# Sharing the FP4 rounding between the Vector engine and GpSimd, folding the layer-norm centering into neighbouring instructions, and reordering the finish schedule

A Trainium2 kernel in raw Bass, reviewed for correctness before it was run.

## The reference

~~~python
import numpy as np
import jax
import jax.numpy as jnp
def _softmax(x, axis=-1):
    return jax.nn.softmax(x, axis=axis)
def _gelu(x):
    return jax.nn.gelu(x, approximate=True)
def _silu(x):
    return jax.nn.silu(x)
def _sigmoid(x):
    return jax.nn.sigmoid(x)
def _layernorm(x, axis=-1, eps=1e-05):
    m = jnp.mean(x, axis=axis, keepdims=True)
    v = jnp.var(x, axis=axis, keepdims=True)
    return (x - m) / jnp.sqrt(v + eps)
def _scatter_add(tgt, idx, src, axis=0):
    return tgt.at[idx].add(src)
def _segment_sum(src, seg, n):
    return jax.ops.segment_sum(src, seg, n)
kernel_name = 'mk_seq_postln_d1_jaxref_r8_98d79b'
def setup_inputs(seed: int=0):
    np.random.seed(seed)
    _w = jnp.asarray
    def _L0_attn_setup():
        import jax, jax.numpy as jnp
        import numpy as np
        NUM_HEADS = 16
        def _sinusoid_rel_pos(seq_len, dim):
            pos = jnp.arange(seq_len - 1, -1, -1, dtype=jnp.float32)
            inv_freq = 1.0 / 10000.0 ** (jnp.arange(0, dim, 2, dtype=jnp.float32) / dim)
            ang = pos[:, None] * inv_freq[None, :]
            return jnp.concatenate([jnp.sin(ang), jnp.cos(ang)], axis=-1)
        def _rel_shift(x):
            B, H, S, L = x.shape
            x = jnp.pad(x, ((0, 0), (0, 0), (0, 0), (1, 0)))
            x = x.reshape(B, H, L + 1, S)
            return x[:, :, 1:S + 1, :]
        key = jax.random.key(seed)
        ks = jax.random.split(key, 8)
        B, S, C = (2, 256, 128)
        Dk, Dv, H = (128, 128, NUM_HEADS)
        dk = Dk // H
        scale = 0.02
        return {'x': jax.random.normal(ks[0], (B, S, C), dtype=jnp.float32), 'Wq': jax.random.normal(ks[1], (C, Dk), dtype=jnp.float32) * scale, 'Wk': jax.random.normal(ks[2], (C, Dk), dtype=jnp.float32) * scale, 'Wv': jax.random.normal(ks[3], (C, Dv), dtype=jnp.float32) * scale, 'u': jax.random.normal(ks[4], (H, dk), dtype=jnp.float32) * scale, 'v': jax.random.normal(ks[5], (H, dk), dtype=jnp.float32) * scale, 'Wo': jax.random.normal(ks[6], (Dv, C), dtype=jnp.float32) * scale, 'bo': jnp.zeros((C,), dtype=jnp.float32)}
    _L0_attn_in = _L0_attn_setup()
    def _L0_ffn_setup():
        import jax, jax.numpy as jnp
        import numpy as np
        BLOCK = 16
        _GRID = jnp.array([0.0, 0.5, 1.0, 1.5, 2.0, 3.0, 4.0, 6.0], dtype=jnp.float32)
        _MID = jnp.array([0.25, 0.75, 1.25, 1.75, 2.5, 3.5, 5.0], dtype=jnp.float32)
        def fp4_quant_dequant(x):
            shape = x.shape
            xb = x.reshape(shape[:-1] + (shape[-1] // BLOCK, BLOCK))
            scale = jnp.max(jnp.abs(xb), axis=-1, keepdims=True) / 6.0
            scale = jnp.maximum(scale, jnp.float32(1e-12))
            xn = xb / scale
            idx = jnp.searchsorted(_MID, jnp.abs(xn))
            q = _GRID[idx] * jnp.sign(xn) * scale
            return q.reshape(shape)
        def fp4_linear(x, w):
            xq = fp4_quant_dequant(x)
            wq = fp4_quant_dequant(w)
            return jnp.einsum('bsk,nk->bsn', xq, wq)
        key = jax.random.key(seed)
        k1, k2, k3, k4 = jax.random.split(key, 4)
        H, I = (128, 352)
        x = jax.random.normal(k1, (4, 512, H), dtype=jnp.float32)
        w_gate = jax.random.normal(k2, (I, H), dtype=jnp.float32) * 0.02
        w_up = jax.random.normal(k3, (I, H), dtype=jnp.float32) * 0.02
        w_down = jax.random.normal(k4, (H, I), dtype=jnp.float32) * 0.02
        return {'x': x, 'w_gate': w_gate, 'w_up': w_up, 'w_down': w_down}
    _L0_ffn_in = _L0_ffn_setup()
    _d = {'L0_attn_x': _L0_attn_in['x'], 'L0_attn_Wq': _L0_attn_in['Wq'], 'L0_attn_Wk': _L0_attn_in['Wk'], 'L0_attn_Wv': _L0_attn_in['Wv'], 'L0_attn_u': _L0_attn_in['u'], 'L0_attn_v': _L0_attn_in['v'], 'L0_attn_Wo': _L0_attn_in['Wo'], 'L0_attn_bo': _L0_attn_in['bo'], 'L0_ffn_w_gate': _L0_ffn_in['w_gate'], 'L0_ffn_w_up': _L0_ffn_in['w_up'], 'L0_ffn_w_down': _L0_ffn_in['w_down']}
    _x0 = _d['L0_attn_x']
    _d['L0_attn_x'] = jax.random.normal(jax.random.fold_in(jax.random.key(seed), 1), (1, 2048, 128), dtype=_x0.dtype)
    del _x0
    return _d
def reference(L0_attn_x, L0_attn_Wq, L0_attn_Wk, L0_attn_Wv, L0_attn_u, L0_attn_v, L0_attn_Wo, L0_attn_bo, L0_ffn_w_gate, L0_ffn_w_up, L0_ffn_w_down):
    def _L0_attn_ref(x, Wq, Wk, Wv, u, v, Wo, bo):
        import jax, jax.numpy as jnp
        import numpy as np
        NUM_HEADS = 16
        def _sinusoid_rel_pos(seq_len, dim):
            pos = jnp.arange(seq_len - 1, -1, -1, dtype=jnp.float32)
            inv_freq = 1.0 / 10000.0 ** (jnp.arange(0, dim, 2, dtype=jnp.float32) / dim)
            ang = pos[:, None] * inv_freq[None, :]
            return jnp.concatenate([jnp.sin(ang), jnp.cos(ang)], axis=-1)
        def _rel_shift(x):
            B, H, S, L = x.shape
            x = jnp.pad(x, ((0, 0), (0, 0), (0, 0), (1, 0)))
            x = x.reshape(B, H, L + 1, S)
            return x[:, :, 1:S + 1, :]
        B, S, C = x.shape
        H = NUM_HEADS
        dk = Wq.shape[1] // H
        dv = Wv.shape[1] // H
        Q = (x @ Wq).reshape(B, S, H, dk).transpose(0, 2, 1, 3)
        K = (x @ Wk).reshape(B, S, H, dk).transpose(0, 2, 1, 3)
        V = (x @ Wv).reshape(B, S, H, dv).transpose(0, 2, 1, 3)
        r = _sinusoid_rel_pos(S, dk)
        term1 = jnp.einsum('bhqd,bhkd->bhqk', Q, K)
        term2 = jnp.einsum('bhqd,kd->bhqk', Q, r)
        term3 = jnp.einsum('hd,bhkd->bhk', u, K)[:, :, None, :]
        term4 = jnp.einsum('hd,kd->hk', v, r)[None, :, None, :]
        scores = (term1 + term3 + _rel_shift(term2 + term4)) / jnp.sqrt(jnp.asarray(dk, dtype=x.dtype))
        attn = jax.nn.softmax(scores, axis=-1)
        out = jnp.einsum('bhqk,bhkd->bqhd', attn, V).reshape(B, S, H * dv)
        return out @ Wo + bo
    def _L0_ffn_ref(x, w_gate, w_up, w_down):
        import jax, jax.numpy as jnp
        import numpy as np
        BLOCK = 16
        _GRID = jnp.array([0.0, 0.5, 1.0, 1.5, 2.0, 3.0, 4.0, 6.0], dtype=jnp.float32)
        _MID = jnp.array([0.25, 0.75, 1.25, 1.75, 2.5, 3.5, 5.0], dtype=jnp.float32)
        def fp4_quant_dequant(x):
            shape = x.shape
            xb = x.reshape(shape[:-1] + (shape[-1] // BLOCK, BLOCK))
            scale = jnp.max(jnp.abs(xb), axis=-1, keepdims=True) / 6.0
            scale = jnp.maximum(scale, jnp.float32(1e-12))
            xn = xb / scale
            idx = jnp.searchsorted(_MID, jnp.abs(xn))
            q = _GRID[idx] * jnp.sign(xn) * scale
            return q.reshape(shape)
        def fp4_linear(x, w):
            xq = fp4_quant_dequant(x)
            wq = fp4_quant_dequant(w)
            return jnp.einsum('bsk,nk->bsn', xq, wq)
        gate = fp4_linear(x, w_gate)
        y = fp4_linear(x, w_up)
        h = jax.nn.silu(gate) * y
        return fp4_linear(h, w_down)
    x = L0_attn_x
    x = _layernorm(x + _L0_attn_ref(x, L0_attn_Wq, L0_attn_Wk, L0_attn_Wv, L0_attn_u, L0_attn_v, L0_attn_Wo, L0_attn_bo), axis=-1)
    x = _layernorm(x + _L0_ffn_ref(x, L0_ffn_w_gate, L0_ffn_w_up, L0_ffn_w_down), axis=-1)
    return x
_drawn_inputs = setup_inputs
def setup_inputs(seed=0):
    import zlib
    import numpy as np
    out = dict(_drawn_inputs(seed))
    spreads = {'L0_attn_bo': (0.0, 0.1)}
    factors = {'L0_attn_Wq': 8.0,
     'L0_attn_Wk': 8.0,
     'L0_attn_Wv': 8.0,
     'L0_attn_u': 8.0,
     'L0_attn_v': 8.0,
     'L0_attn_Wo': 8.0,
     'L0_ffn_w_gate': 5.563,
     'L0_ffn_w_up': 5.313,
     'L0_ffn_w_down': 5.314}
    for name, (base, spread) in spreads.items():
        noise = np.random.default_rng([zlib.crc32(name.encode()), seed]).standard_normal(out[name].shape)
        drawn = base * np.exp(spread * noise) if base else spread * noise
        out[name] = jnp.asarray(drawn.astype(out[name].dtype))
    for name, factor in factors.items():
        out[name] = (out[name] * factor).astype(out[name].dtype)
    return out
~~~

## The kernel before

This version passed the check below.

Parts that the change does not touch are left out, as marked.

~~~python
from contextlib import ExitStack
import numpy as np
import concourse.bass as bass
from concourse import mybir
ALU = mybir.AluOpType
ACT = mybir.ActivationFunctionType
AX = mybir.AxisListType
F32 = mybir.dt.float32
BF16 = mybir.dt.bfloat16
S, C, H = 2048, 128, 16
DK = C // H
T = S // 128
INNER = 352
SCALE = float(DK) ** -0.5
NEG = -1.0e30
LN_EPS = 1e-5
COMBOS = 6
TYPE_ROWS = COMBOS * DK
SCORE_ROWS = 2 * TYPE_ROWS
SHIFT_ROW = SCORE_ROWS
STACK_ROWS = SHIFT_ROW + 2
Q_RUNS = [(0, 0, 3), (3, 1, 2), (5, 2, 1)]
K_RUNS = [(0, 3), (3, 2), (5, 1)]
STACK_DMAS = 4 * len(Q_RUNS) + 2 * len(K_RUNS)
RING = 3
STEPS = T + 1
LEAD = STEPS + 2
ALL_STEPS = H * STEPS
BODY = RING * STEPS
TURNS = 4
SLOTS = 2
STRIP_DIAGONAL = 128
ECOLS = 512
# ... lines 34 to 56 left out
QU, RA, KK = range(3)
MIDS_C = 2.0 ** 22 + 1
HALF_GRID = 1.5 * 2.0 ** 22
TIE_DOWN = 1.0 - 2.0 ** -22
BLK = 16
CH = [(0, 128), (128, 128), (256, 96)]
W_COLS = 2 * 3 * 128 + INNER
def blocks(ap):
    return ap.rearrange("p (n b) -> p n b", b=BLK)
def wide(ap, n):
    shape = list(ap.shape)
    return ap.rearrange("p (n o) -> p n o", o=1).to_broadcast([shape[0], shape[1], n])
class Fp4:
    def __init__(self, sb, name, width):
        nb = width // BLK
        self.top = sb(name + "_top", [128, nb], F32)
        self.scl = sb(name + "_scl", [128, nb], F32)
        self.inv = sb(name + "_inv", [128, nb], F32)
        self.a = sb(name + "_a", [128, width], F32)
        self.low = sb(name + "_low", [128, width], F32)
        self.high = sb(name + "_high", [128, width], F32)
        self.ss = sb(name + "_ss", [128, width], F32)
    def dve(self, dve, link, dst, mag, scaled, signed, signed_count, ready):
        link(dve.tensor_reduce(self.top[:], blocks(mag), AX.X, ALU.max))
        dve.tensor_scalar(self.scl[:], self.top[:], 1.0 / 6.0, 1e-12, ALU.mult, ALU.max).then_inc(scaled[0], 1)
        dve.wait_ge(*scaled)
        link(dve.reciprocal(self.inv[:], self.scl[:]))
        link(dve.tensor_scalar(self.inv[:], self.inv[:], TIE_DOWN, None, ALU.mult))
        link(dve.tensor_tensor(blocks(self.a[:]), blocks(mag), wide(self.inv[:], BLK), ALU.mult))
        link(dve.tensor_scalar(self.low[:], self.a[:], 1.0, HALF_GRID, ALU.min, ALU.add))
        link(dve.tensor_scalar(self.a[:], self.a[:], 1.0, None, ALU.max))
        link(dve.scalar_tensor_tensor(self.high[:], self.a[:], MIDS_C, self.a[:], ALU.mult, ALU.subtract))
        link(dve.scalar_tensor_tensor(self.high[:], self.a[:], MIDS_C, self.high[:], ALU.mult, ALU.subtract))
        link(dve.scalar_tensor_tensor(self.a[:], self.low[:], HALF_GRID + 1, self.high[:], ALU.subtract, ALU.add))
        dve.wait_ge(signed, signed_count)
        dve.tensor_tensor(dst, self.a[:], self.ss[:], ALU.mult).then_inc(ready, 1)
    def pool(self, pool, sgn, scaled, scaled_count, signed):
        pool.wait_ge(scaled, scaled_count)
        pool.tensor_tensor(blocks(self.ss[:]), blocks(sgn), wide(self.scl[:], BLK), ALU.mult).then_inc(signed, 1)
def load_stack(sp, kind, part, rows, qst, kst, r, loaded):
    for v in range(2):
        if kind == KK:
            for first, n in K_RUNS:
                at = first * DK
                sp.dma_start(kst[at:at + n * DK, r, v, :], part[KK, 0:n, rows, 0:S]).then_inc(loaded, 16)
        else:
            ahead = v if kind == RA else 0
            for first, p, n in Q_RUNS:
                at = (TYPE_ROWS if kind == RA else 0) + first * DK
# ... lines 106 to 108 left out
def program(nc, a, out):
    part = nc.dram_tensor("parts", (3, 3, 128, S + 1), BF16, kind="Internal").ap()
    with ExitStack() as ctx:
        def sb(name, shape, dt, scope=ctx):
            return scope.enter_context(nc.sbuf_tensor(name, shape, dt))
        def sem(name):
            return ctx.enter_context(nc.semaphore(name))
        banks = ctx.enter_context(nc.psum_tensor("banks", [128, 8, 512], F32))
# ... lines 117 to 155 left out
        with ExitStack() as pre:
# ... lines 157 to 167 left out
            with nc.Block() as block:
                @block.sync
                def _(sp):
                    sp.dma_start(wq[:], a["L0_attn_Wq"]).then_inc(in_w, 16)
                    sp.dma_start(wqs[:], a["wq_swapped"]).then_inc(in_w, 16)
                    sp.dma_start(wk[:], a["L0_attn_Wk"]).then_inc(in_w, 16)
                    sp.dma_start(bias[:], a["head_bias"]).then_inc(in_w, 16)
                    for c in range(4):
                        end = 512 * c + 512 + (c == 3)
# ... lines 177 to 255 left out
                def _(dve):
                    dve.memset(prt[:, RA, :, S:S + 1], 0.0).then_inc(lo_done[RA], 1)
                    dve.wait_ge(in_w, 64)
                    for c in range(4):
                        at = slice(512 * c, 512 * c + 512)
                        q, qs = banks[:, 3 * (c % 2), :], banks[:, 3 * (c % 2) + 1, :]
                        dve.wait_ge(proj_done, 3 * c + 2)
                        dve.tensor_scalar(val[:, QU, c % 2, :], q, bias[:, 0:1], None, ALU.add).then_inc(whole[QU], 1)
                        dve.wait_ge(in_turn[c], 32)
                        dve.scalar_tensor_tensor(term[:, 0, :], q, bias[:, 1:2], turn[:, 0, at],
                                                 ALU.add, ALU.mult).then_inc(turned, 1)
                        dve.scalar_tensor_tensor(term[:, 1, :], qs, bias[:, 2:3], turn[:, 1, at],
                                                 ALU.add, ALU.mult).then_inc(turned, 1)
                        dve.wait_ge(turned, 2 * c + 2)
                        dve.tensor_tensor(val[:, RA, c % 2, :], term[:, 0, :], term[:, 1, :], ALU.add) \
                            .then_inc(whole[RA], 1)
                        for n in (QU, RA):
# ... lines 273 to 275 left out
                            dve.tensor_tensor(res[:, n, :], val[:, n, c % 2, :], prt[:, n, 0, at],
                                              ALU.subtract).then_inc(res_done[n], 1)
                        dve.wait_ge(mid_done[RA], c + 1)
                        dve.tensor_tensor(prt[:, RA, 2, at], res[:, RA, :], prt[:, RA, 1, at],
                                          ALU.subtract).then_inc(lo_done[RA], 1)
                @block.gpsimd
                def _(pool):
                    pool.memset(strip[:], 0.0).then_inc(strip_clear, 1)
                    for c in range(4):
# ... lines 285 to 288 left out
                        pool.tensor_tensor(res[:, KK, :], val[:, KK, c % 2, :], prt[:, KK, 0, at],
                                           ALU.subtract).then_inc(res_done[KK], 1)
                        for n in (KK, QU):
                            pool.wait_ge(mid_done[n], c + 1)
                            pool.tensor_tensor(prt[:, n, 2, at], res[:, n, :], prt[:, n, 1, at],
                                               ALU.subtract).then_inc(lo_done[n], 1)
        attention(nc, ctx, a, out, banks, masks, eye32, nat, z, nshift, xb, part, xb_in, borow, wguT, wdT,
                  o_raw, zprod, qst, kst, stack_in, urow, strip, no_next, in_rest, fixed_in, until_finish)
def attention(nc, ctx, a, out, banks, masks, eye32, nat, z, nshift, xb, part, xb_in, borow, wguT, wdT,
              o_raw, zprod, qst, kst, stack_in, urow, strip, no_next, in_rest, fixed_in, until_finish):
    eye, m_pb = masks[:, 0, :], masks[:, 1, :]
    def sb(name, shape, dt, scope=ctx):
        return scope.enter_context(nc.sbuf_tensor(name, shape, dt))
    def sem(name):
        return ctx.enter_context(nc.semaphore(name))
# ... lines 304 to 320 left out
    nat_z = sem("nat_z")
    z_sum = sem("z_sum")
    z_done = sem("z_done")
    w_pad = sem("w_pad")
    w_in = sem("w_in")
    w_mag_done = sem("w_mag_done")
    w_sgn_done = sem("w_sgn_done")
    w_scaled = sem("w_scaled")
    w_signed = sem("w_signed")
    w_quant = sem("w_quant")
    w_T = sem("w_T")
    w_chain = sem("w_chain")
    v_zero = sem("v_zero")
    v_staged = sem("v_staged")
    def max_event(P, half):
        return 2 * P + half + 2 * max(0, (P - 1 + half) // STEPS)
    def shift_event(h):
        return 2 * STEPS * (h + 1) + 2 * h + (h < H - 1)
    EVENTS = 2 * STEPS + 2
    MASKS = 2 * T + 8
    def mask_event(G):
        return MASKS * (G // STEPS) + min(2 * (G % STEPS) + 2, 2 * T) + 8 * (G % STEPS == T)
    with ExitStack() as att:
# ... lines 344 to 361 left out
        with nc.Block() as block:
# ... lines 363 to 389 left out
            def _(pe):
# ... lines 391 to 397 left out
                def max_pass(k, P, half):
# ... lines 399 to 406 left out
                    for b in range(2):
# ... lines 408 to 426 left out
                        for n, (dst_ap, lhsT, rhs) in enumerate(todo):
                            ins = pe.matmul(dst_ap, lhsT, rhs, start=(n == 0), stop=(n == len(todo) - 1),
                                            skip_group_check=True)
                    ins.then_inc(max_ready, 1)
                four_eyes = eye.rearrange("p (o c) -> p o c", o=1).to_broadcast([128, 4, 128])
                def scores(k, G, x):
# ... lines 433 to 457 left out
                    for m, (dst_ap, lhsT, rhs) in enumerate(todo):
                        ins = pe.matmul(dst_ap, lhsT, rhs, start=(m == 0), stop=(m == len(todo) - 1),
                                        skip_group_check=True)
                    ins.then_inc(score_ready, 1)
                def values(k, G):
                    h, jb = G // STEPS, G % STEPS
# ... lines 464 to 482 left out
                def step(k, G):
                    P = G + LEAD
# ... lines 485 to 517 left out
                for c, (r0, n) in enumerate(CH):
                    ins = pe.transpose(banks[0:n, 2, 128 * c:128 * c + 128],
                                       w_mag[:, 768 + r0:768 + r0 + n], eye32[:])
                ins.then_inc(w_T, 1)
                values(None, ALL_STEPS - 1)
            @block.scalar
            def _(act):
                def step(k, G):
# ... lines 526 to 528 left out
                    for x in range(4):
                        n = 4 * G + x
                        act.wait_ge(score_ready, val(k, n + 1, 4 * STEPS))
                        act.activation(et[:, g, x, :], piece(n), ACT.Exp, scale=SCALE).then_inc(exp_done, 1)
                act.wait_ge(w_pad, 1)
                for m, w in enumerate(("L0_ffn_w_gate", "L0_ffn_w_up")):
                    for c, (r0, n) in enumerate(CH):
                        at = (3 * m + c) * 128
                        act.dma_start(w_sgn[0:n, at:at + 128], a[w][r0:r0 + n, :]).then_inc(w_in, 16)
                act.dma_start(w_sgn[:, 768:W_COLS], a["L0_ffn_w_down"]).then_inc(w_in, 16)
                act.wait_ge(w_in, 112)
                act.activation(w_mag[:], w_sgn[:], ACT.Abs).then_inc(w_mag_done, 1)
                act.wait_ge(w_mag_done, 1)
                act.activation(w_sgn[:], w_sgn[:], ACT.Sign).then_inc(w_sgn_done, 1)
                for G in range(RING):
                    step(None, G)
# ... lines 545 to 555 left out
            def _(dve):
                def shift_parts(k, h):
# ... lines 558 to 563 left out
                    dve.wait_ge(max_parts, val(k, 4 * h + 1, 4))
                    dve.tensor_tensor(m1[:, 1, :], m1[:, 0, :], zh, ALU.max).then_inc(max_parts, 1)
                    dve.wait_ge(max_parts, val(k, 4 * h + 2, 4))
                    if h >= 1:
                        dve.wait_ge(shift_kept, val(k, h, 1))
                    dve.tensor_scalar(nhl[:, 0, :], m1[:, 1, :], -1.0, None, ALU.mult).then_inc(max_parts, 1)
                    dve.wait_ge(max_parts, val(k, 4 * h + 3, 4))
                    dve.scalar_tensor_tensor(nhl[:, 1, :], m1[:, 1, :], -1.0, nhl[:, 0, :], ALU.mult,
                                             ALU.subtract).then_inc(max_parts, 1)
                def max_step(k, P):
                    h, t = P // STEPS, P % STEPS
                    if t == 0 and h >= 1:
# ... lines 576 to 582 left out
                        dve.tensor_tensor(nshift[:, hh, :].rearrange("p o t -> p (o t)"), nhl[:, 0, :], nhl[:, 1, :],
                                          ALU.add).then_inc(shift_kept, 1)
                    if P >= ALL_STEPS and k is None:
                        return
                    for half in range(2):
                        e = max_event(P, half)
                        dve.wait_ge(max_ready, val(k, e + 1, EVENTS))
                        if t < T and half in (t // 8, (t + 1) // 8):
# ... lines 591 to 595 left out
                            dve.tensor_tensor_reduce(out=masked_scores[:, half, rest], in0=slot(e)[:, rest],
                                                     in1=strip[:, at + rest.start:at + rest.stop], scale=1.0,
                                                     scalar=-3.0e38, op0=ALU.add, op1=ALU.max,
                                                     accum_out=mx[:, half, t:t + 1]).then_inc(max_taken, 1)
                        elif t < T:
                            dve.tensor_reduce(mx[:, half, t:t + 1], slot(e), AX.X, ALU.max).then_inc(max_taken, 1)
                        else:
                            dve.tensor_reduce(mx[:, 2, 8 * half:8 * half + 8],
                                              slot(e).rearrange("p (n c) -> p n c", c=128),
                                              AX.X, ALU.max).then_inc(max_taken, 1)
                    if t == T:
                        shift_parts(k, h)
# ... lines 608 to 620 left out
                for P in range(LEAD):
                    if P == STEPS - 3:
# ... lines 623 to 627 left out
                        dve.tensor_tensor(z[:], z[:], no_next[:].rearrange("p (o t) -> p o t", o=1)
                                          .to_broadcast([128, H, T]), ALU.add).then_inc(z_done, 1)
                        dve.wait_ge(z_done, 1)
                    max_step(None, P)
# ... lines 632 to 635 left out
                        step(k, G)
                for G in range(BODY * TURNS + 2, ALL_STEPS):
                    step(None, G)
                done = [0]
                def link(ins):
                    done[0] += 1
                    ins.then_inc(w_chain, 1)
                    dve.wait_ge(w_chain, done[0])
                dve.wait_ge(w_mag_done, 1)
                w_fp4.dve(dve, link, w_mag[:], w_mag[:], (w_scaled, 1), w_signed, 1, w_quant)
                dve.wait_ge(pv_done, ALL_STEPS)
                dve.tensor_copy(o_raw[:, H - 1, :], pv_bank).then_inc(pv_free, 1)
            @block.gpsimd
            def _(pool):
                pool.memset(w_sgn[:], 0.0).then_inc(w_pad, 1)
                pool.memset(zeros[:], 0.0).then_inc(v_zero, 1)
                pool.memset(vst[:], 0.0).then_inc(v_zero, 1)
                pool.wait_ge(v_zero, 2)
                pool.memset(vst[:, :, :, DK:DK + 1], 1.0).then_inc(v_zero, 1)
# ... lines 655 to 659 left out
                def step(k, G):
                    h, jb = G // STEPS, G % STEPS
                    e = et[:, G % RING, :, :].rearrange("p x c -> p (x c)")
                    if jb < T:
                        pool.wait_ge(exp_done, val(k, 4 * G + jb // 4 + 1, 4 * STEPS))
                        cell = e[0:1, 128 * jb - 1:128 * jb] if jb > 0 else spare[:]
                        pool.tensor_tensor(cell, zeros[0:1, 0:1], zeros[0:1, 0:1], ALU.add).then_inc(masked, 1)
                        tile = e[:, 128 * jb:128 * jb + 128]
                        pool.affine_select(tile, tile, [[1, 128]], ALU.is_ge, 0.0, base=0, channel_multiplier=-1) \
                            .then_inc(masked, 1)
                    else:
                        for x in range(4):
                            four = et[:, G % RING, x, :].rearrange("p (n c) -> p n c", n=4)
                            pool.wait_ge(exp_done, val(k, 4 * G + x + 1, 4 * STEPS))
                            pool.tensor_tensor(four[:, :, 127:128].rearrange("p n c -> p (n c)"), zeros[:], zeros[:],
                                               ALU.add).then_inc(masked, 1)
                            pool.affine_select(four[:, :, 0:127], four[:, :, 0:127], [[0, 4], [-1, 127]],
                                               ALU.is_ge, 0.0, base=-2, channel_multiplier=1).then_inc(masked, 1)
# ... lines 678 to 680 left out
                pool.tensor_tensor(nat[:, :, 0:C], nat[:, :, 0:C],
                                   urow[:].rearrange("p (o c) -> p o c", o=1).to_broadcast([128, T, C]),
                                   ALU.add).then_inc(nat_q, 1)
                pool.wait_ge(nat_q, 1)
                pool.tensor_tensor(zprod, nat[:, :, 0:C], nat[:, :, 2 * C:3 * C], ALU.mult).then_inc(nat_z, 1)
                stage(None, 0)
                stage(None, 1)
                pool.wait_ge(xb_in, 32)
                pool.tensor_tensor(xb[:], xb[:], borow[:].rearrange("p (o c) -> p o c", o=1)
                                   .to_broadcast([128, T, C]), ALU.add)
                step(None, 0)
                with pool.Fori(0, TURNS) as k:
                    for G in range(1, BODY + 1):
                        step(k, G)
                for G in range(BODY * TURNS + 1, ALL_STEPS):
                    step(None, G)
                pool.wait_ge(w_sgn_done, 1)
                w_fp4.pool(pool, w_sgn[:], w_scaled, 1, w_signed)
    until_finish.close()
    finish(nc, ctx, a, out, banks, eye32, nat, z, nshift, xb, o_raw, wguT, wdT)
BT = 4
NB = T // BT
def finish(nc, ctx, a, out, banks, eye32, nat, z, nshift, xb, o_raw, wguT, wdT):
    def sb(name, shape, dt):
        return ctx.enter_context(nc.sbuf_tensor(name, shape, dt))
    def sem(name):
        return ctx.enter_context(nc.semaphore(name))
    BC = BT * C
    HI = 2 * INNER
# ... lines 710 to 726 left out
    h_sgn = sb("h_sgn", [128, 2, HI], F32)
    hq = sb("hq", [128, 2, HI], F32)
    hqT = sb("hqT", [128, 2, BT, 3, 128], F32)
    yo = sb("yo", [128, 2, BC], F32)
    x_fp4 = Fp4(sb, "x_fp4", BC)
    h_fp4 = Fp4(sb, "h_fp4", HI)
    y = [sb(f"y{n}", [128, BC], F32) for n in range(2)]
    square = sb("square", [128, 2, BC], F32)
    total = [sb(f"total{n}", [128, BT], F32) for n in range(2)]
    mean = [sb(f"mean{n}", [128, BT], F32) for n in range(2)]
    var = [sb(f"var{n}", [128, BT], F32) for n in range(2)]
    rstd = [sb(f"rstd{n}", [128, BT], F32) for n in range(2)]
    wo_in = sem("wo_in")
    half_set = sem("half_set")
    o_T = sem("o_T")
    o_even = sem("o_even")
    o_odd = sem("o_odd")
    zs_done = sem("zs_done")
    ez_done = sem("ez_done")
    zv_done = sem("zv_done")
    att_done = sem("att_done")
    att_T = sem("att_T")
    att_copied = sem("att_copied")
    wo_done = sem("wo_done")
    centered = [sem(f"centered{n}") for n in range(2)]
    squared = [sem(f"squared{n}") for n in range(2)]
    veps_done = [sem(f"veps_done{n}") for n in range(2)]
    rstd_done = [sem(f"rstd_done{n}") for n in range(2)]
    bank5_read = sem("bank5_read")
    x1_done = sem("x1_done")
    x_parts = sem("x_parts")
    x_scaled = sem("x_scaled")
    x_signed = sem("x_signed")
    xq_done = sem("xq_done")
    xq_T = sem("xq_T")
    xq_copied = sem("xq_copied")
    gu_done = sem("gu_done")
    gate_done = sem("gate_done")
    hid_done = sem("hid_done")
    h_parts = sem("h_parts")
    h_scaled = sem("h_scaled")
    h_signed = sem("h_signed")
    hq_done = sem("hq_done")
    hq_T = sem("hq_T")
    hq_copied = sem("hq_copied")
    down_done = sem("down_done")
    yo_done = sem("yo_done")
    stored = [sem("stored_0"), sem("stored_1")]
    chain = sem("dve_chain")
    x_out = out.rearrange("b (n t p) c -> (b n) p t c", p=128, t=BT)
    def tiles(ap):
        return ap.rearrange("p (t c) -> p t c", t=BT)
    def o_view(h):
        return banks[:, h % 4, :].rearrange("p (c q d) -> p q c d", c=4, q=4)[:, :, :, 0:DK + 1]
    def o_dst(h):
        return o_nat[:, :, h, :].rearrange("p (q c) d -> p q c d", q=4)
    ORDER = ((1, "hidden0"), (2, "down_b"), (1, "silu1"), (2, "down"), (0, "wo"), (1, "quant_h0"), (0, "norm1"), (1, "hidden1"), (-1, "attend"), (0, "norm1_out"), (2, "norm2_out"), (0, "quant_x"), (0, "silu0"), (1, "down_a"), (1, "quant_h1"))
    def run(stages):
        for s in range(-1, NB + 2):
            for lag, name in ORDER:
                b = s - lag
                if 0 <= b < NB and name in stages:
                    stages[name](b)
    with nc.Block() as block:
        @block.sync
        def _(sp):
            sp.dma_start(wo[:], a["L0_attn_Wo"]).then_inc(wo_in, 16)
            def store(b):
                sp.wait_ge(yo_done, b + 1)
                sp.dma_start(x_out[b], tiles(yo[:, b % 2, :])).then_inc(stored[b % 2], 16)
            run({"norm2_out": store})
            for n in range(2):
                sp.wait_ge(stored[n], 16 * (NB // 2))
        @block.tensor
        def _(pe):
            for h in range(H):
                if h >= 4:
                    pe.wait_ge(o_even if h % 2 == 0 else o_odd, h // 2 - 1)
                for c in range(4):
                    ins = pe.transpose(banks[:, h % 4, 128 * c:128 * c + 128],
                                       o_raw[:, h, 128 * c:128 * c + 128], eye32[:])
                ins.then_inc(o_T, 1)
            pe.wait_ge(o_even, H // 2)
            pe.wait_ge(o_odd, H // 2)
            pe.wait_ge(wo_in, 16)
            def attend(b):
                p = b % 2
                pe.wait_ge(att_done, b + 1)
# ... lines 815 to 818 left out
                for i in range(BT):
                    c = slice(C * i, C * i + C)
                    ins = pe.transpose(banks[:, 4, c], att[:, p, c], eye32[:])
                ins.then_inc(att_T, 1)
            def out_product(b):
                p = b % 2
                pe.wait_ge(att_copied, b + 1)
                if b >= 1:
                    pe.wait_ge(bank5_read, max(b, 2 * b - 1))
                for i in range(BT):
                    c = slice(C * i, C * i + C)
                    ins = pe.matmul(banks[:, 5, c], attT[:, p, c], wo[:], start=True, stop=True)
                ins.then_inc(wo_done, 1)
            def quant_x(b):
                p = b % 2
                pe.wait_ge(xq_done, b + 1)
                pe.wait_ge(att_copied, min(b + 2, NB))
                for i in range(BT):
                    c = slice(C * i, C * i + C)
                    ins = pe.transpose(banks[:, 4, c], xq[:, p, c], eye32[:])
                ins.then_inc(xq_T, 1)
            def gate_up(b, hf):
                pe.wait_ge(xq_copied, b + 1)
                for i in (2 * hf, 2 * hf + 1):
# ... lines 843 to 845 left out
                    for m in range(2):
                        ins = pe.matmul(banks[:, 2 * (t % 2) + m, 0:INNER], xqT[:, b % 2, C * i:C * i + C],
                                        wguT[:, m, 0:INNER], start=True, stop=True)
                    ins.then_inc(gu_done, 1)
            def quant_h(b, hf):
                n = 2 * b + hf
                pe.wait_ge(hq_done, n + 1)
                if n >= 1:
                    pe.wait_ge(hq_copied, n)
                for i in range(2):
                    for c, (r0, w) in enumerate(CH):
                        bank, at = (6, 256 * i + 128 * c) if c < 2 else (7, 128 * i)
                        ins = pe.transpose(banks[0:w, bank, at:at + 128],
                                           hq[:, n % 2, INNER * i + r0:INNER * i + r0 + w], eye32[:])
                ins.then_inc(hq_T, 1)
            def down(b, hf):
                pe.wait_ge(hq_copied, 2 * b + hf + 1)
                if hf == 0:
                    pe.wait_ge(bank5_read, min(2 * b + 2, NB + b))
                for i in (2 * hf, 2 * hf + 1):
                    for c, (r0, w) in enumerate(CH):
                        ins = pe.matmul(banks[:, 5, C * i:C * i + C], hqT[0:w, b % 2, i, c, :], wdT[0:w, c, :],
                                        start=(c == 0), stop=(c == 2))
                if hf == 1:
                    ins.then_inc(down_done, 1)
            run({"attend": attend, "wo": out_product, "quant_x": quant_x,
                 "down_a": lambda b: down(b, 0), "down_b": lambda b: down(b, 1),
# ... lines 873 to 875 left out
        def _(act):
            act.wait_ge(zs_done, 1)
            act.activation(ez[:], zs[:], ACT.Exp, scale=SCALE).then_inc(ez_done, 1)
            for h in range(0, H, 2):
                act.wait_ge(o_T, h + 1)
                act.copy(o_dst(h), o_view(h)).then_inc(o_even, 1)
            def attend(b):
                act.wait_ge(att_T, b + 1)
                act.copy(attT[:, b % 2, :], banks[:, 4, :]).then_inc(att_copied, 1)
            def silu(b, hf):
                for t in (BT * b + 2 * hf, BT * b + 2 * hf + 1):
                    act.wait_ge(gu_done, t + 1)
                    if t >= 2:
                        act.wait_ge(hid_done, t - 1)
                    act.activation(gate[:, t % 2, :], banks[:, 2 * (t % 2), 0:INNER], ACT.Silu) \
                        .then_inc(gate_done, 1)
            def parts(b, hf):
                n = 2 * b + hf
                act.wait_ge(hid_done, 2 * n + 2)
                if n >= 2:
                    act.wait_ge(h_signed, n - 1)
                    act.wait_ge(hq_done, n - 1)
                act.activation(h_mag[:, n % 2, :], hid[:, n % 2, :], ACT.Abs).then_inc(h_parts, 1)
                act.activation(h_sgn[:, n % 2, :], hid[:, n % 2, :], ACT.Sign).then_inc(h_parts, 1)
            def squares(n, b):
                act.wait_ge(centered[n], b + 1)
                if b >= 1:
                    act.wait_ge(rstd_done[n], b)
                for i in range(BT):
                    ins = act.activation(square[:, n, C * i:C * i + C], y[n][:, C * i:C * i + C], ACT.Square,
                                         accum_out=var[n][:, i:i + 1])
                ins.then_inc(squared[n], 1)
            def norm1_out(b):
                act.wait_ge(x1_done, b + 1)
                if b >= 1:
                    act.wait_ge(x_signed, b)
                    act.wait_ge(xq_done, b)
                act.activation(x_mag[:], x1[:, b, :], ACT.Abs).then_inc(x_parts, 1)
                act.activation(x_sgn[:], x1[:, b, :], ACT.Sign).then_inc(x_parts, 1)
            def quant_x(b):
                act.wait_ge(xq_T, b + 1)
                if b >= 2:
                    act.wait_ge(gu_done, BT * (b - 1))
                act.copy(xqT[:, b % 2, :], banks[:, 4, :]).then_inc(xq_copied, 1)
            def quant_h(b, hf):
# ... lines 921 to 932 left out
        def _(pool):
# ... lines 934 to 936 left out
            def weigh_next(b):
# ... lines 938 to 940 left out
                pool.tensor_tensor(zv[:, b % 2, :, :, :],
                                   nat[:, t, 3 * C:4 * C].rearrange("p t (h d) -> p t h d", h=H),
                                   ez[:, :, t].rearrange("p h (t o) -> p t h o", o=1)
                                   .to_broadcast([128, BT, H, DK]), ALU.mult).then_inc(zv_done, 1)
            weigh_next(0)
            weigh_next(1)
            def norm(n, b):
                pool.wait_ge(squared[n], b + 1)
                pool.tensor_scalar(var[n][:], var[n][:], 1.0 / C, LN_EPS, ALU.mult, ALU.add).then_inc(veps_done[n], 1)
                pool.wait_ge(veps_done[n], b + 1)
                if b >= 1:
                    pool.wait_ge(x1_done if n == 0 else yo_done, b)
                pool.tensor_tensor(rstd[n][:], var[n][:], half[:], ALU.pow).then_inc(rstd_done[n], 1)
            def norm1(b):
                norm(0, b)
                if b + 2 < NB:
                    weigh_next(b + 2)
            def quant_x(b):
                pool.wait_ge(x_parts, 2 * b + 2)
                if b >= 1:
                    pool.wait_ge(xq_done, b)
                x_fp4.pool(pool, x_sgn[:], x_scaled, b + 1, x_signed)
            def quant_h(b, hf):
                n = 2 * b + hf
                pool.wait_ge(h_parts, 2 * n + 2)
                if n >= 1:
                    pool.wait_ge(hq_done, n)
                h_fp4.pool(pool, h_sgn[:, n % 2, :], h_scaled, n + 1, h_signed)
            run({"norm1": norm1, "down": lambda b: norm(1, b), "quant_x": quant_x,
                 "quant_h0": lambda b: quant_h(b, 0), "quant_h1": lambda b: quant_h(b, 1)})
        @block.vector
        def _(dve):
            done = [0]
            def link(ins):
                done[0] += 1
                ins.then_inc(chain, 1)
                dve.wait_ge(chain, done[0])
            dve.tensor_tensor(zs[:], z[:], nshift[:], ALU.add).then_inc(zs_done, 1)
            for h in range(1, H, 2):
                dve.wait_ge(o_T, h + 1)
# ... lines 981 to 986 left out
            link(dve.reciprocal(rden[:], rden[:]))
            def attend(b):
                p, t = b % 2, slice(BT * b, BT * b + BT)
                dve.wait_ge(zv_done, b + 1)
                link(dve.tensor_tensor(zv[:, p, :, :, :], zv[:, p, :, :, :], o_nat[:, t, :, 0:DK], ALU.add))
                if b >= 2:
                    dve.wait_ge(att_T, b - 1)
                dve.tensor_tensor(att[:, p, :].rearrange("p (t h d) -> p t h d", t=BT, h=H), zv[:, p, :, :, :],
                                  rden[:, t, :].rearrange("p t (h e) -> p t h e", e=1)
                                  .to_broadcast([128, BT, H, DK]), ALU.mult).then_inc(att_done, 1)
            def center(n, product, residual):
                dve.tensor_tensor(tiles(y[n][:]), tiles(product), residual, ALU.add).then_inc(bank5_read, 1)
                uses[0] += 1
                dve.wait_ge(bank5_read, uses[0])
                link(dve.tensor_reduce(total[n][:], tiles(y[n][:]), AX.X, ALU.add))
                link(dve.tensor_scalar(mean[n][:], total[n][:], 1.0 / C, None, ALU.mult))
                dve.tensor_tensor(tiles(y[n][:]), tiles(y[n][:]), wide(mean[n][:], C), ALU.subtract) \
                    .then_inc(centered[n], 1)
            uses = [0]
            def norm1(b):
                dve.wait_ge(wo_done, b + 1)
                if b >= 1:
                    dve.wait_ge(x1_done, b)
                center(0, banks[:, 5, :], xb[:, BT * b:BT * b + BT, :])
            def norm1_out(b):
                dve.wait_ge(rstd_done[0], b + 1)
                dve.tensor_tensor(tiles(x1[:, b, :]), tiles(y[0][:]), wide(rstd[0][:], C), ALU.mult) \
                    .then_inc(x1_done, 1)
            def down(b):
                dve.wait_ge(down_done, b + 1)
                if b >= 1:
                    dve.wait_ge(yo_done, b)
                center(1, banks[:, 5, :], tiles(x1[:, b, :]))
            def norm2_out(b):
                dve.wait_ge(rstd_done[1], b + 1)
                if b >= 2:
                    dve.wait_ge(stored[b % 2], 16 * (b // 2))
                dve.tensor_tensor(tiles(yo[:, b % 2, :]), tiles(y[1][:]), wide(rstd[1][:], C), ALU.mult) \
                    .then_inc(yo_done, 1)
            def quant_x(b):
                dve.wait_ge(x_parts, 2 * b + 2)
                if b >= 2:
                    dve.wait_ge(xq_T, b - 1)
                x_fp4.dve(dve, link, xq[:, b % 2, :], x_mag[:], (x_scaled, b + 1), x_signed, b + 1, xq_done)
            def hidden(b, hf):
                for t in (BT * b + 2 * hf, BT * b + 2 * hf + 1):
                    dve.wait_ge(gate_done, t + 1)
                    if t % 2 == 0 and t >= 4:
                        dve.wait_ge(h_parts, t - 2)
                    dve.tensor_tensor(hid[:, (t // 2) % 2, INNER * (t % 2):INNER * (t % 2) + INNER],
                                      gate[:, t % 2, :], banks[:, 2 * (t % 2) + 1, 0:INNER], ALU.mult) \
                        .then_inc(hid_done, 1)
            def quant_h(b, hf):
                n = 2 * b + hf
                dve.wait_ge(h_parts, 2 * n + 2)
                if n >= 2:
                    dve.wait_ge(hq_T, n - 1)
                h_fp4.dve(dve, link, hq[:, n % 2, :], h_mag[:, n % 2, :], (h_scaled, n + 1), h_signed, n + 1,
                          hq_done)
            run({"attend": attend, "hidden0": lambda b: hidden(b, 0), "hidden1": lambda b: hidden(b, 1),
                 "norm1": norm1, "norm1_out": norm1_out, "down": down,
                 "quant_x": quant_x, "norm2_out": norm2_out,
                 "quant_h0": lambda b: quant_h(b, 0), "quant_h1": lambda b: quant_h(b, 1)})
_INS = ["L0_attn_x", "L0_attn_Wq", "L0_attn_Wk", "L0_attn_Wv", "L0_attn_u", "L0_attn_v", "L0_attn_Wo",
        "L0_attn_bo", "L0_ffn_w_gate", "L0_ffn_w_up", "L0_ffn_w_down"]
def kernel(**inputs):
    import concourse.bacc as bacc
    from concourse.bass_utils import run_bass_kernel_spmd
# ... lines 1055 to 1064 left out
    aps = {n: nc.dram_tensor(n, x.shape, mybir.dt.from_np(x.dtype), kind="ExternalInput").ap()
           for n, x in arrays.items()}
    out = nc.dram_tensor("out", (1, S, C), F32, kind="ExternalOutput").ap()
# ... lines 1068 to 1071 left out
~~~

## The change

The change takes work off the Vector engine in the FFN and finish phases. In `Fp4`, the low-range rounding (`min` then add `HALF_GRID`) moves to GpSimd. It reads `a` while the Vector engine computes the high-range part from a new buffer `top_a`. Layer-norm centering no longer makes its own pass: `tensor_tensor_reduce` adds the residual and sums each tile, ACT takes the negated mean as the bias of `Square`, and the final scale is one `tensor_scalar` doing `(y + nmean) * rstd`. `ORDER` puts `norm2_out` and `norm1_out` ahead of `attend`.

~~~diff
--- before.py
+++ after.py
@@ -72,28 +72,31 @@
         self.top = sb(name + "_top", [128, nb], F32)
         self.scl = sb(name + "_scl", [128, nb], F32)
         self.inv = sb(name + "_inv", [128, nb], F32)
         self.a = sb(name + "_a", [128, width], F32)
+        self.top_a = sb(name + "_top_a", [128, width], F32)
         self.low = sb(name + "_low", [128, width], F32)
         self.high = sb(name + "_high", [128, width], F32)
         self.ss = sb(name + "_ss", [128, width], F32)
-    def dve(self, dve, link, dst, mag, scaled, signed, signed_count, ready):
+    def dve(self, dve, link, dst, mag, scaled, divided, signed, count, ready):
         link(dve.tensor_reduce(self.top[:], blocks(mag), AX.X, ALU.max))
-        dve.tensor_scalar(self.scl[:], self.top[:], 1.0 / 6.0, 1e-12, ALU.mult, ALU.max).then_inc(scaled[0], 1)
-        dve.wait_ge(*scaled)
+        dve.tensor_scalar(self.scl[:], self.top[:], 1.0 / 6.0, 1e-12, ALU.mult, ALU.max).then_inc(scaled, 1)
+        dve.wait_ge(scaled, count)
         link(dve.reciprocal(self.inv[:], self.scl[:]))
         link(dve.tensor_scalar(self.inv[:], self.inv[:], TIE_DOWN, None, ALU.mult))
-        link(dve.tensor_tensor(blocks(self.a[:]), blocks(mag), wide(self.inv[:], BLK), ALU.mult))
-        link(dve.tensor_scalar(self.low[:], self.a[:], 1.0, HALF_GRID, ALU.min, ALU.add))
-        link(dve.tensor_scalar(self.a[:], self.a[:], 1.0, None, ALU.max))
-        link(dve.scalar_tensor_tensor(self.high[:], self.a[:], MIDS_C, self.a[:], ALU.mult, ALU.subtract))
-        link(dve.scalar_tensor_tensor(self.high[:], self.a[:], MIDS_C, self.high[:], ALU.mult, ALU.subtract))
+        dve.tensor_tensor(blocks(self.a[:]), blocks(mag), wide(self.inv[:], BLK), ALU.mult).then_inc(divided, 1)
+        dve.wait_ge(divided, count)
+        link(dve.tensor_scalar(self.top_a[:], self.a[:], 1.0, None, ALU.max))
+        link(dve.scalar_tensor_tensor(self.high[:], self.top_a[:], MIDS_C, self.top_a[:], ALU.mult, ALU.subtract))
+        link(dve.scalar_tensor_tensor(self.high[:], self.top_a[:], MIDS_C, self.high[:], ALU.mult, ALU.subtract))
+        dve.wait_ge(signed, 2 * count)
         link(dve.scalar_tensor_tensor(self.a[:], self.low[:], HALF_GRID + 1, self.high[:], ALU.subtract, ALU.add))
-        dve.wait_ge(signed, signed_count)
         dve.tensor_tensor(dst, self.a[:], self.ss[:], ALU.mult).then_inc(ready, 1)
-    def pool(self, pool, sgn, scaled, scaled_count, signed):
-        pool.wait_ge(scaled, scaled_count)
+    def pool(self, pool, sgn, scaled, divided, signed, count):
+        pool.wait_ge(scaled, count)
         pool.tensor_tensor(blocks(self.ss[:]), blocks(sgn), wide(self.scl[:], BLK), ALU.mult).then_inc(signed, 1)
+        pool.wait_ge(divided, count)
+        pool.tensor_scalar(self.low[:], self.a[:], 1.0, HALF_GRID, ALU.min, ALU.add).then_inc(signed, 1)
 def load_stack(sp, kind, part, rows, qst, kst, r, loaded):
     for v in range(2):
         if kind == KK:
             for first, n in K_RUNS:
@@ -326,8 +329,9 @@
     w_mag_done = sem("w_mag_done")
     w_sgn_done = sem("w_sgn_done")
     w_scaled = sem("w_scaled")
     w_signed = sem("w_signed")
+    w_divided = sem("w_divided")
     w_quant = sem("w_quant")
     w_T = sem("w_T")
     w_chain = sem("w_chain")
     v_zero = sem("v_zero")
@@ -641,9 +645,9 @@
                     done[0] += 1
                     ins.then_inc(w_chain, 1)
                     dve.wait_ge(w_chain, done[0])
                 dve.wait_ge(w_mag_done, 1)
-                w_fp4.dve(dve, link, w_mag[:], w_mag[:], (w_scaled, 1), w_signed, 1, w_quant)
+                w_fp4.dve(dve, link, w_mag[:], w_mag[:], w_scaled, w_divided, w_signed, 1, w_quant)
                 dve.wait_ge(pv_done, ALL_STEPS)
                 dve.tensor_copy(o_raw[:, H - 1, :], pv_bank).then_inc(pv_free, 1)
             @block.gpsimd
             def _(pool):
@@ -694,9 +698,9 @@
                         step(k, G)
                 for G in range(BODY * TURNS + 1, ALL_STEPS):
                     step(None, G)
                 pool.wait_ge(w_sgn_done, 1)
-                w_fp4.pool(pool, w_sgn[:], w_scaled, 1, w_signed)
+                w_fp4.pool(pool, w_sgn[:], w_scaled, w_divided, w_signed, 1)
     until_finish.close()
     finish(nc, ctx, a, out, banks, eye32, nat, z, nshift, xb, o_raw, wguT, wdT)
 BT = 4
 NB = T // BT
@@ -732,9 +736,9 @@
     h_fp4 = Fp4(sb, "h_fp4", HI)
     y = [sb(f"y{n}", [128, BC], F32) for n in range(2)]
     square = sb("square", [128, 2, BC], F32)
     total = [sb(f"total{n}", [128, BT], F32) for n in range(2)]
-    mean = [sb(f"mean{n}", [128, BT], F32) for n in range(2)]
+    nmean = [sb(f"nmean{n}", [128, BT], F32) for n in range(2)]
     var = [sb(f"var{n}", [128, BT], F32) for n in range(2)]
     rstd = [sb(f"rstd{n}", [128, BT], F32) for n in range(2)]
     wo_in = sem("wo_in")
     half_set = sem("half_set")
@@ -747,17 +751,18 @@
     att_done = sem("att_done")
     att_T = sem("att_T")
     att_copied = sem("att_copied")
     wo_done = sem("wo_done")
-    centered = [sem(f"centered{n}") for n in range(2)]
+    summed = [sem(f"summed{n}") for n in range(2)]
     squared = [sem(f"squared{n}") for n in range(2)]
     veps_done = [sem(f"veps_done{n}") for n in range(2)]
     rstd_done = [sem(f"rstd_done{n}") for n in range(2)]
     bank5_read = sem("bank5_read")
     x1_done = sem("x1_done")
     x_parts = sem("x_parts")
     x_scaled = sem("x_scaled")
     x_signed = sem("x_signed")
+    x_divided = sem("x_divided")
     xq_done = sem("xq_done")
     xq_T = sem("xq_T")
     xq_copied = sem("xq_copied")
     gu_done = sem("gu_done")
@@ -765,8 +770,9 @@
     hid_done = sem("hid_done")
     h_parts = sem("h_parts")
     h_scaled = sem("h_scaled")
     h_signed = sem("h_signed")
+    h_divided = sem("h_divided")
     hq_done = sem("hq_done")
     hq_T = sem("hq_T")
     hq_copied = sem("hq_copied")
     down_done = sem("down_done")
@@ -779,9 +785,9 @@
     def o_view(h):
         return banks[:, h % 4, :].rearrange("p (c q d) -> p q c d", c=4, q=4)[:, :, :, 0:DK + 1]
     def o_dst(h):
         return o_nat[:, :, h, :].rearrange("p (q c) d -> p q c d", q=4)
-    ORDER = ((1, "hidden0"), (2, "down_b"), (1, "silu1"), (2, "down"), (0, "wo"), (1, "quant_h0"), (0, "norm1"), (1, "hidden1"), (-1, "attend"), (0, "norm1_out"), (2, "norm2_out"), (0, "quant_x"), (0, "silu0"), (1, "down_a"), (1, "quant_h1"))
+    ORDER = ((1, "hidden0"), (2, "down_b"), (1, "silu1"), (2, "down"), (0, "wo"), (1, "quant_h0"), (0, "norm1"), (1, "hidden1"), (2, "norm2_out"), (0, "norm1_out"), (-1, "attend"), (0, "quant_x"), (0, "silu0"), (1, "down_a"), (1, "quant_h1"))
     def run(stages):
         for s in range(-1, NB + 2):
             for lag, name in ORDER:
                 b = s - lag
@@ -892,24 +898,24 @@
             def parts(b, hf):
                 n = 2 * b + hf
                 act.wait_ge(hid_done, 2 * n + 2)
                 if n >= 2:
-                    act.wait_ge(h_signed, n - 1)
+                    act.wait_ge(h_signed, 2 * n - 2)
                     act.wait_ge(hq_done, n - 1)
                 act.activation(h_mag[:, n % 2, :], hid[:, n % 2, :], ACT.Abs).then_inc(h_parts, 1)
                 act.activation(h_sgn[:, n % 2, :], hid[:, n % 2, :], ACT.Sign).then_inc(h_parts, 1)
             def squares(n, b):
-                act.wait_ge(centered[n], b + 1)
+                act.wait_ge(summed[n], b + 1)
                 if b >= 1:
                     act.wait_ge(rstd_done[n], b)
                 for i in range(BT):
                     ins = act.activation(square[:, n, C * i:C * i + C], y[n][:, C * i:C * i + C], ACT.Square,
-                                         accum_out=var[n][:, i:i + 1])
+                                         bias=nmean[n][:, i:i + 1], accum_out=var[n][:, i:i + 1])
                 ins.then_inc(squared[n], 1)
             def norm1_out(b):
                 act.wait_ge(x1_done, b + 1)
                 if b >= 1:
-                    act.wait_ge(x_signed, b)
+                    act.wait_ge(x_signed, 2 * b)
                     act.wait_ge(xq_done, b)
                 act.activation(x_mag[:], x1[:, b, :], ACT.Abs).then_inc(x_parts, 1)
                 act.activation(x_sgn[:], x1[:, b, :], ACT.Sign).then_inc(x_parts, 1)
             def quant_x(b):
@@ -958,15 +964,15 @@
             def quant_x(b):
                 pool.wait_ge(x_parts, 2 * b + 2)
                 if b >= 1:
                     pool.wait_ge(xq_done, b)
-                x_fp4.pool(pool, x_sgn[:], x_scaled, b + 1, x_signed)
+                x_fp4.pool(pool, x_sgn[:], x_scaled, x_divided, x_signed, b + 1)
             def quant_h(b, hf):
                 n = 2 * b + hf
                 pool.wait_ge(h_parts, 2 * n + 2)
                 if n >= 1:
                     pool.wait_ge(hq_done, n)
-                h_fp4.pool(pool, h_sgn[:, n % 2, :], h_scaled, n + 1, h_signed)
+                h_fp4.pool(pool, h_sgn[:, n % 2, :], h_scaled, h_divided, h_signed, n + 1)
             run({"norm1": norm1, "down": lambda b: norm(1, b), "quant_x": quant_x,
                  "quant_h0": lambda b: quant_h(b, 0), "quant_h1": lambda b: quant_h(b, 1)})
         @block.vector
         def _(dve):
@@ -994,25 +1000,31 @@
                 dve.tensor_tensor(att[:, p, :].rearrange("p (t h d) -> p t h d", t=BT, h=H), zv[:, p, :, :, :],
                                   rden[:, t, :].rearrange("p t (h e) -> p t h e", e=1)
                                   .to_broadcast([128, BT, H, DK]), ALU.mult).then_inc(att_done, 1)
             def center(n, product, residual):
-                dve.tensor_tensor(tiles(y[n][:]), tiles(product), residual, ALU.add).then_inc(bank5_read, 1)
+                for i in range(BT):
+                    c = slice(C * i, C * i + C)
+                    ins = dve.tensor_tensor_reduce(out=y[n][:, c], in0=product[:, c], in1=residual[:, i, :], scale=1.0,
+                                                   scalar=0.0, op0=ALU.add, op1=ALU.add, accum_out=total[n][:, i:i + 1])
+                ins.then_inc(bank5_read, 1)
                 uses[0] += 1
                 dve.wait_ge(bank5_read, uses[0])
-                link(dve.tensor_reduce(total[n][:], tiles(y[n][:]), AX.X, ALU.add))
-                link(dve.tensor_scalar(mean[n][:], total[n][:], 1.0 / C, None, ALU.mult))
-                dve.tensor_tensor(tiles(y[n][:]), tiles(y[n][:]), wide(mean[n][:], C), ALU.subtract) \
-                    .then_inc(centered[n], 1)
+                dve.tensor_scalar(nmean[n][:], total[n][:], -1.0 / C, None, ALU.mult).then_inc(summed[n], 1)
+            def scaled(dst, n, ready):
+                for i in range(BT):
+                    c = slice(C * i, C * i + C)
+                    ins = dve.tensor_scalar(dst[:, c], y[n][:, c], nmean[n][:, i:i + 1], rstd[n][:, i:i + 1],
+                                            ALU.add, ALU.mult)
+                ins.then_inc(ready, 1)
             uses = [0]
             def norm1(b):
                 dve.wait_ge(wo_done, b + 1)
                 if b >= 1:
                     dve.wait_ge(x1_done, b)
                 center(0, banks[:, 5, :], xb[:, BT * b:BT * b + BT, :])
             def norm1_out(b):
                 dve.wait_ge(rstd_done[0], b + 1)
-                dve.tensor_tensor(tiles(x1[:, b, :]), tiles(y[0][:]), wide(rstd[0][:], C), ALU.mult) \
-                    .then_inc(x1_done, 1)
+                scaled(x1[:, b, :], 0, x1_done)
             def down(b):
                 dve.wait_ge(down_done, b + 1)
                 if b >= 1:
                     dve.wait_ge(yo_done, b)
@@ -1020,15 +1032,14 @@
             def norm2_out(b):
                 dve.wait_ge(rstd_done[1], b + 1)
                 if b >= 2:
                     dve.wait_ge(stored[b % 2], 16 * (b // 2))
-                dve.tensor_tensor(tiles(yo[:, b % 2, :]), tiles(y[1][:]), wide(rstd[1][:], C), ALU.mult) \
-                    .then_inc(yo_done, 1)
+                scaled(yo[:, b % 2, :], 1, yo_done)
             def quant_x(b):
                 dve.wait_ge(x_parts, 2 * b + 2)
                 if b >= 2:
                     dve.wait_ge(xq_T, b - 1)
-                x_fp4.dve(dve, link, xq[:, b % 2, :], x_mag[:], (x_scaled, b + 1), x_signed, b + 1, xq_done)
+                x_fp4.dve(dve, link, xq[:, b % 2, :], x_mag[:], x_scaled, x_divided, x_signed, b + 1, xq_done)
             def hidden(b, hf):
                 for t in (BT * b + 2 * hf, BT * b + 2 * hf + 1):
                     dve.wait_ge(gate_done, t + 1)
                     if t % 2 == 0 and t >= 4:
@@ -1040,10 +1051,9 @@
                 n = 2 * b + hf
                 dve.wait_ge(h_parts, 2 * n + 2)
                 if n >= 2:
                     dve.wait_ge(hq_T, n - 1)
-                h_fp4.dve(dve, link, hq[:, n % 2, :], h_mag[:, n % 2, :], (h_scaled, n + 1), h_signed, n + 1,
-                          hq_done)
+                h_fp4.dve(dve, link, hq[:, n % 2, :], h_mag[:, n % 2, :], h_scaled, h_divided, h_signed, n + 1, hq_done)
             run({"attend": attend, "hidden0": lambda b: hidden(b, 0), "hidden1": lambda b: hidden(b, 1),
                  "norm1": norm1, "norm1_out": norm1_out, "down": down,
                  "quant_x": quant_x, "norm2_out": norm2_out,
                  "quant_h0": lambda b: quant_h(b, 0), "quant_h1": lambda b: quant_h(b, 1)})
~~~

## The check

The check is the build for the chip, then a run in the instruction-level simulator with its race detector on. The run must end, and the outputs must be finite and agree with the reference within bounds. The ways it can end:

A. it passes
B. a data race: two accesses to the same memory (SBUF, PSUM or DRAM) that nothing orders, a PSUM bank conflict among them
C. a semaphore race: a wait that different increments can meet, or an increment or clear that is not ordered with a wait and can change what the wait sees
D. deadlock or hang: instructions wait on each other for ever, whether the build finds the cycle, the simulator stops, or the run times out
E. NaN or inf turns up in an output or on the way
F. wrong values: finite, but they differ from the reference by more than the check allows
G. a read of memory that was never written or still holds another tile's data, or an access out of bounds
H. the build refuses the kernel: no space, an operand or instruction that the hardware rules do not allow, or a check of the builder such as low-precision accumulation
I. the chip stops the program with an error

## The review, before the run

**FP4 buffers shared by two engines.**
- `self.a` is written by DVE and released by `divided`. Both engines then only read it: DVE into `top_a`, GpSimd into `low`.
- DVE overwrites `a` only after `dve.wait_ge(signed, 2 * count)`, and the second increment per trip is the `low` instruction itself. The next trip's write to `a` comes later in DVE order, so GpSimd's read is covered.
- GpSimd rewrites `low` after `divided` of the new trip, and after `xq_done`/`hq_done` of the old one. DVE's read of `low` is linked before either.
- `ss` keeps its old guard. Both `ss` and `low` are complete at `2 * count`.

**Counts on the signed semaphores.** They now rise by two per use, from GpSimd only.
- `parts(n)` reuses slot `n % 2`, last used by trip n-2, which is the (n-1)th use. The value needed is 2(n-1), and the code has `2 * n - 2`.
- `norm1_out(b)` needs b uses, and the code has `2 * b`.
- The weight path passes count 1, so DVE waits for 2 and GpSimd supplies 2.
- `scaled` and `divided` rise once per trip against b+1, n+1 and 1.

**Weight path deadlock.** GpSimd reaches `w_fp4.pool` after all its steps, and those need nothing DVE does after its own last step. `w_quant` already depended on `w_signed`, and DVE raises `w_scaled` and `w_divided` before it waits on `w_signed`, so no new cycle appears.

**Layer-norm buffers.**
- Four `tensor_tensor_reduce` instructions fill `y` and `total`. The last increments `bank5_read`, and DVE waits on it before forming `nmean`. Signalling only from the last of an in-order series matches the existing ACT `squares`.
- ACT reads `y` and `nmean` after `summed`.
- DVE's `scaled` reads them after `rstd_done`, which follows `squared`, which follows `summed`. That also closes the same-engine read-after-write on `nmean`.
- The next `center` waits for `x1_done` or `yo_done` at b. It therefore follows `scaled(b)` and ACT's reads.
- `rstd` is still rewritten only after `x1_done`/`yo_done`.
- The `bank5_read` increment count per `center` is still one, so PE's `max(b, 2 * b - 1)` and `min(2 * b + 2, NB + b)` hold.

**New ORDER.** Each step now runs hidden1(s-1), norm2_out(s-2), norm1_out(s), attend(s+1), quant_x(s).
- `norm2_out` needs `rstd_done[1]` from "down", earlier in the same step.
- PE's `quant_x(b)` needs `att_copied` at b+2, meaning attend(b+1), which is still just before it. Bank 4 therefore still alternates attend then quant_x.
- attend(b+2) at step b+1 needs `weigh_next(b+2)`, issued by norm1(b) at step b.
- wo(b) needs attend(b) from step b-1.
- Every visible wait points backwards in the common order, so there is no cycle.

**Numerics.**
- `Square` with bias `nmean` gives (y - mean)², and `scaled` gives the same centered product as before.
- The row sum may round differently and could move a value across an FP4 midpoint. That exposure existed before.
- `HALF_GRID` rounding needs only fp32 min and add, which GpSimd's `tensor_scalar` provides. The scale and init of 1.0 and 0.0 are neutral for a sum.

**Operand rules.** PSUM is only `in0` of the reduce, with one PSUM input, as the Trainium skill's PSUM page requires. The two pointer scalars share a dtype, fp32, and its VectorE page requires the same dtype for both. GpSimd touches SBUF only. Slices are full 128-partition, 128-column pieces, and every new buffer is fully written before it is read.

**Space.** This is the place of least trust, since many allocations are not shown. `top_a` adds 4480 bytes per partition in attention, and 2048 + 2816 in finish. From the visible shapes and plausible hidden ones, finish comes to roughly 197 KiB and attention to roughly 201 KiB. The Trainium skill's SBUF page gives about 208 KiB usable. Three more semaphores should still fit.

Chances: A 84%, B 4%, C 1%, D 2%, E 1%, F 3%, G 1%, H 4%, I 0%.

Forecast: A

## The result

The version passed the check.

## Why

The pass shows that the build accepted the kernel, the race detector found nothing and the values agreed. The orderings below come from reading the printed lines. Every slip named is a deduction and was not run.

**`a` and `low` between the two engines.** DVE writes `a` and raises `divided`; GpSimd waits `pool.wait_ge(divided, count)` before reading it into `low`. Meanwhile DVE only reads `a`, because the upper clamp now writes `top_a`. Had `max` stayed in place on `a`, DVE could have overwritten it under GpSimd's read.

**The moved wait.** `dve.wait_ge(signed, 2 * count)` now stands before the instruction that reads `low` and overwrites `a`. GpSimd raises `signed` twice per use, first for `ss`, then for `low`. At count 1 the values are 1 and 2, so a wait for 1 could pass with `low` still unwritten. Leaving the wait at its old place, before the final multiply, would have left both the read of `low` and the write of `a` unordered.

**Other readers of the doubled counts.** `act.wait_ge(h_signed, 2 * n - 2)` asks for n-1 complete uses, and `act.wait_ge(x_signed, 2 * b)` asks for b. Beside each stands a wait on `hq_done` or `xq_done`. These rise only after DVE has itself waited for the full `signed` count, so they already imply the same order.

**No cycle inside `Fp4`.** DVE issues `scaled`, then `divided`, and waits on `signed` only afterwards. GpSimd waits in the same order, so each wait has its increment earlier in the partner's code.

**`y`, `total` and `nmean`.** The chain is `bank5_read`, `summed`, `squared`, `veps_done`, `rstd_done`, then `scaled`. It orders ACT's reads after DVE's writes, and it also covers DVE's own later read of `nmean`. The next `center` on the same `n` waits for `x1_done` or `yo_done` at b, and those come from `scaled`. So neither `y` nor `nmean` is rewritten while in use.

**`bank5_read`.** Four instructions now read bank 5, but only the last one increments. Each `center` still adds one. Before `wo(b)`, for b ≥ 1, there are b from `norm1` and b-1 from `down`, which is the 2b-1 in PE's wait. An increment inside the loop would have let PE rewrite the bank too early.

**`ORDER`.** DVE's `attend(s+1)` moves behind `norm2_out(s-2)` and `norm1_out(s)`, but stays before `quant_x(s)`. PE's `att_copied` wait in `quant_x` therefore still points backwards. The engines shown share one list, so their common order survives.

**Numerics.** `Square` with bias `nmean` computes (y - mean)² and does not subtract two large sums. `scaled` computes (y - mean) · rstd, the same quantity as before. `HALF_GRID` lies where fp32 steps by 0.5, so the add performs the same rounding provided GpSimd rounds its fp32 result as DVE did.

**What the evidence does not settle.** Some allocations and waits are in omitted lines, including those guarding `zv` and part of PE's `attend`. The pass is the only evidence for them. The margin in values and in SBUF space is not shown, and neither is any speed gain.

## On a chip

A simulator pass leaves open whether, on a chip, one increment on the last of four DVE or ACT instructions also covers the writes of the three before it, and whether GpSimd rounds the moved `min` and add exactly as the simulator does. The code relies on the first, since it signals only from the last of the four in `center`, `scaled` and `squares`; nothing shown decides either question.

## The review in hindsight

The forecast was right. The deciding step was following `a` and `low` in both directions: "DVE overwrites `a` only after `dve.wait_ge(signed, 2 * count)`, and the second increment per trip is the `low` instruction itself." That closes the read-after-write on `low` and the write-after-read on `a` with one line. The review then recounted every other printed reader of the doubled semaphores.

It also traced `nmean` through ACT and GpSimd back to DVE, which closes the same-engine hazard that no direct wait covers.

Two points rested on less than a line of code. Signalling from the last of four DVE instructions was accepted because ACT's `squares` does so, which is an analogy between engines. GpSimd's rounding of the moved instruction was asserted; the printed code already used its `tensor_scalar` with multiply and add, but not with `min`. The space estimate included guessed shapes and was rightly marked as the least trusted place. The pass shows that none of the three failed this check; it does not confirm the estimated figures.

## What to carry to other kernels

When one step of an in-place chain moves to another engine, check both directions on the shared buffer: the mover's read must finish before the chain overwrites the buffer, and its result must be complete before the chain reads it. When a semaphore starts to rise twice per use, recount every wait on it, including those on engines the change seems not to concern. When a stage is split into several instructions, recount its increments against every wait, and check whether an increment on the last one covers the earlier ones on that engine; for a series of DMAs it need not.
